# A change to a kernel

A Trainium2 kernel in Tile. Each change is traced through the code before it is run; then its result is given, and at the end why.

## The inputs

From the reference program:

~~~python
kernel_name = 'mk_sandwich_d1_jaxref_r4_c457a6'
~~~

The reference program's inputs, by name, type and shape:

~~~text
L0_attn_x: float32 [1, 4096, 256]
L0_attn_w_attn: float32 [768, 256]
L0_attn_b_attn: float32 [768]
L0_attn_la_attn: float32 [32, 256]
L0_attn_lb_attn: float32 [768, 32]
L0_attn_w_proj: float32 [256, 256]
L0_attn_b_proj: float32 [256]
L0_attn_la_proj: float32 [32, 256]
L0_attn_lb_proj: float32 [256, 32]
L0_ffn_qweights: int32 [6, 256, 256]
L0_ffn_scales: float32 [6, 256, 16]
L0_ffn_biases: float32 [6, 256]
L0_ffn_lora_a: float32 [6, 32, 256]
L0_ffn_lora_b: float32 [6, 256, 32]
L0_ffn_ln_gamma: float32 [3, 256]
L0_ffn_ln_beta: float32 [3, 256]
~~~

## The kernel

This version passes the check below.

~~~python
from contextlib import ExitStack
from itertools import chain
import concourse.bass as bass
import concourse.tile as tile
from concourse import mybir
from concourse._compat import with_exitstack
from concourse.bass import ds, ts
from concourse.masks import make_identity
F32 = mybir.dt.float32
I32 = mybir.dt.int32
F32R = mybir.dt.float32r
AF = mybir.ActivationFunctionType
ALU = mybir.AluOpType
AX = mybir.AxisListType
PSUM = bass.MemoryType.PSUM
DRAM = bass.MemoryType.DRAM
P = 128
NEG = -3.0e38
EPS = 1e-5
LEAD = 5
@with_exitstack
def tile_layer(
    ctx: ExitStack,
    tc: tile.TileContext,
    x: bass.AP,
    w_attn_t: bass.AP,
    b_attn: bass.AP,
    la_attn: bass.AP,
    lb_attn_t: bass.AP,
    w_proj_t: bass.AP,
    b_proj: bass.AP,
    la_proj: bass.AP,
    lb_proj_t: bass.AP,
    qweights: bass.AP,
    scales: bass.AP,
    biases: bass.AP,
    lora_a: bass.AP,
    lora_b_t: bass.AP,
    ln_gamma: bass.AP,
    ln_beta: bass.AP,
    out: bass.AP,
):
    nc = tc.nc
    T, C = x.shape
    H, HD, R = 16, 16, 32
    G = H // 4
    CH = 512
    NT = CH // P
    NCH = T // CH
    NC = C // P
    NB = ln_gamma.shape[0]
    GS = C // scales.shape[2]
    VW = HD + 1
    LORA_SCALE = 0.5
    SM_SCALE = 1.0 / 4.0
    const = ctx.enter_context(tc.tile_pool(name="const", bufs=1))
    small = ctx.enter_context(tc.tile_pool(name="small", bufs=3))
    dram = ctx.enter_context(tc.tile_pool(name="dram", bufs=1, space=DRAM))
    first = ctx.enter_context(ExitStack())
    kv = first.enter_context(tc.tile_pool(name="kv", bufs=1))
    work = first.enter_context(tc.tile_pool(name="work", bufs=2))
    stacks = first.enter_context(tc.tile_pool(name="stacks", bufs=2))
    ps_sc = first.enter_context(tc.tile_pool(name="ps_sc", bufs=3, space=PSUM))
    ps_av = first.enter_context(tc.tile_pool(name="ps_av", bufs=1, space=PSUM))
    ps_m = first.enter_context(tc.tile_pool(name="ps_m", bufs=1, space=PSUM))
    def misc():
        return ps_m.tile([P, 512], F32, tag="misc", name="misc")
    def stage(shape, dtype=F32):
        return work.tile(shape, dtype, tag="p", name="stage", bufs=4)
    ident = const.tile([P, P], F32, name="ident")
    make_identity(nc, ident)
    mask = const.tile([P, 1, P], F32, name="mask")
    nc.gpsimd.memset(mask, 0.0)
    nc.gpsimd.affine_select(
        out=mask[:, 0, :],
        in_=mask[:, 0, :],
        pattern=[[-1, P]],
        compare_op=ALU.is_ge,
        fill=NEG,
        base=0,
        channel_multiplier=1,
    )
    neg_half = const.tile([P, NT], F32, name="neg_half")
    nc.gpsimd.memset(neg_half, -0.5)
    maxima = [const.tile([P, NT, 2, HD * 4], F32, name=f"maxima{i}") for i in range(2)]
    for t in maxima:
        nc.gpsimd.memset(t, 0.0)
    ones = const.tile([P, 2, P], F32R, name="ones")
    xs = {}
    def load_x(ch):
        xs[ch] = work.tile([P, NT, C], F32, tag="x", name="x_sb", bufs=2)
        nc.sync.dma_start(xs[ch], x[ts(ch, CH), :].rearrange("(t p) c -> p t c", p=P))
    load_x(0)
    la_a = work.tile([R, 2, C], F32, tag="y", name="la_a", bufs=2)
    nc.scalar.dma_start(la_a[:, 0, :], la_attn)
    nc.scalar.dma_start(la_a[:, 1, :], la_proj)
    nc.vector.tensor_scalar(la_a, la_a, LORA_SCALE, None, ALU.mult)
    lb_a = work.tile([R, 4 * C], F32, tag="tok", name="lb_a", bufs=2)
    nc.scalar.dma_start(lb_a[:, 0 : 3 * C], lb_attn_t)
    nc.scalar.dma_start(lb_a[:, 3 * C :], lb_proj_t)
    w_qkv = const.tile([P, NC, 3 * C], F32, name="w_qkv")
    w_p = const.tile([P, NC, C], F32, name="w_p")
    for i in range(4):
        raw = stage([P, NC, C])
        src = w_proj_t if i == 3 else w_attn_t[:, ts(i, C)]
        nc.scalar.dma_start(raw, src.rearrange("(c p) o -> p c o", p=P))
        for c in range(NC):
            ps = misc()[:, :C]
            nc.tensor.matmul(
                ps,
                lhsT=la_a[:, i // 3, ts(c, P)],
                rhs=lb_a[:, ts(i, C)],
                start=True,
                stop=True,
            )
            dst = w_p[:, c, :] if i == 3 else w_qkv[:, c, ts(i, C)]
            nc.vector.tensor_tensor(dst, ps, raw[:, c, :], ALU.add)
    b_rows = work.tile([8, P], F32, tag="o", name="b_rows", bufs=2)
    nc.gpsimd.memset(b_rows, 0.0)
    nc.scalar.dma_start(b_rows[0:4, :], b_attn[0 : 2 * C].rearrange("(i p) -> i p", p=P))
    b_qk = const.tile([P, 4], F32, name="b_qk")
    ps = misc()
    nc.tensor.transpose(ps[:, :4], b_rows[0:4, :], ident[:4, :4])
    nc.vector.tensor_copy(b_qk, ps[:, :4])
    where = const.tile([P, 2], F32, name="where")
    picks = ident.rearrange("p (i q) -> p i q", i=2)
    for p in range(2):
        nc.vector.tensor_reduce(
            where[:, p : p + 1], picks[:, :, ds(2 * p, 2)], AX.XY, ALU.add
        )
    nc.vector.tensor_copy(ones, where.rearrange("p (a b) -> p a b", b=1).to_broadcast([P, 2, P]))
    b_v = const.tile([P, C], F32, name="b_v")
    nc.scalar.dma_start(b_v, b_attn[ds(2 * C, C)].partition_broadcast(P))
    b_p = const.tile([P, 1, C], F32, name="b_p")
    nc.scalar.dma_start(b_p[:, 0, :], b_proj.partition_broadcast(P))
    b_f1 = const.tile([P, NB, C], F32, name="b_f1")
    for b in range(NB):
        nc.scalar.dma_start(b_f1[:, b, :], biases[2 * b].partition_broadcast(P))
    f_rows = work.tile([3 * NB, C], F32, tag="xnT", name="f_rows", bufs=2)
    nc.scalar.dma_start(f_rows[0:NB, :], ln_gamma)
    nc.scalar.dma_start(f_rows[NB : 2 * NB, :], ln_beta)
    for b in range(NB):
        nc.scalar.dma_start(f_rows[2 * NB + b : 2 * NB + b + 1, :], biases[2 * b + 1 : 2 * b + 2, :])
    f_vecs = const.tile([P, NC, 3 * NB], F32, name="f_vecs")
    ps = misc()
    for c in range(NC):
        nc.tensor.transpose(
            ps[:, ts(c, 3 * NB)], f_rows[:, ts(c, P)], ident[: 3 * NB, : 3 * NB]
        )
    nc.vector.tensor_copy(f_vecs.rearrange("p c n -> p (c n)"), ps[:, : NC * 3 * NB])
    w_f = [const.tile([P, NC, C], F32, name=f"w_f{i}") for i in range(2 * NB)]
    def ffn_weight(i):
        raw = stage([P, NC, C], I32)
        nc.sync.dma_start(raw, qweights[i].rearrange("(c p) d -> p c d", p=P))
        sc = small.tile([P, NC * C // GS, 1], F32, tag="sc", name="sc", bufs=2)
        for c in range(NC):
            n = C // GS
            nc.sync.dma_start(sc[:, ts(c, n), 0], scales[i, ts(c, P), :])
        lab = work.tile([R, 2, C], F32, tag="y", name="lab", bufs=2)
        nc.sync.dma_start(lab[:, 0, :], lora_a[i])
        nc.sync.dma_start(lab[:, 1, :], lora_b_t[i])
        w = stage([P, NC * C // GS, GS])
        nc.gpsimd.tensor_scalar(
            w.rearrange("p g e -> p (g e)"),
            raw.rearrange("p c d -> p (c d)"),
            1.0 / 7.5,
            -1.0,
            ALU.mult,
            ALU.add,
        )
        nc.gpsimd.tensor_tensor(w, w, sc.to_broadcast([P, NC * C // GS, GS]), ALU.mult)
        wv = w.rearrange("p (c g) e -> p c (g e)", c=NC)
        yield
        for c in range(NC):
            ps = misc()[:, :C]
            nc.tensor.matmul(
                ps, lhsT=lab[:, 0, ts(c, P)], rhs=lab[:, 1, :], start=True, stop=False
            )
            for o in range(NC):
                nc.tensor.matmul(
                    ps[:, ts(o, P)],
                    lhsT=wv[:, o, ts(c, P)],
                    rhs=ident,
                    start=False,
                    stop=o == NC - 1,
                )
            nc.scalar.copy(w_f[i][:, c, :], ps)
            yield
    def row_stats(src):
        st = small.tile([P, NT, 6], F32, tag="st", name="st")
        mv = small.tile([P, NT, 2], F32, tag="mv", name="mv")
        for t in range(NT):
            nc.vector.bn_stats(st[:, t, :], src[:, t, :])
            nc.vector.bn_aggr(mv[:, t, :], st[:, t, :])
        rstd = small.tile([P, NT], F32, tag="rstd", name="rstd")
        nc.vector.tensor_scalar(rstd, mv[:, :, 1], EPS, None, ALU.add)
        nc.gpsimd.tensor_tensor(rstd, rstd, neg_half, ALU.pow)
        return mv, rstd
    def normalize(dst, src, mv, rstd):
        for t in range(NT):
            nc.vector.tensor_scalar(
                dst[:, t, :],
                src[:, t, :],
                mv[:, t, 0:1],
                rstd[:, t : t + 1],
                ALU.subtract,
                ALU.mult,
            )
    def to_features(src, c):
        ps = misc()
        for t in range(NT):
            nc.tensor.transpose(ps[:, ts(t, P)], src[:, t, ts(c, P)], ident)
        return ps
    def tok():
        return work.tile([P, NT, C], F32, tag="tok", name="tok", bufs=2)
    vs, ys = {}, {}
    kds, qds, qss, kss = {}, {}, {}, {}
    def project(xnT, i, dst):
        for f in range(NC):
            halves = [
                work.tile([P, CH], F32R, tag=f"half{n}", name=f"half{n}", bufs=2) for n in range(2)
            ]
            ps = misc()
            for c in range(NC):
                nc.tensor.matmul(
                    ps,
                    lhsT=w_qkv[:, c, ds(i * C + f * P, P)],
                    rhs=xnT[:, c, :],
                    start=c == 0,
                    stop=c == NC - 1,
                )
            bias = b_qk[:, 2 * i + f : 2 * i + f + 1]
            nc.scalar.activation(halves[0], ps, AF.Identity, bias=bias, scale=1.0)
            nc.vector.scalar_tensor_tensor(
                halves[1],
                ps,
                bias,
                halves[0].bitcast(F32),
                ALU.add,
                ALU.subtract,
            )
            rows = dst.rearrange("(h r d) t -> h d r t", r=4, d=HD)
            for h in range(P // HD):
                to = rows[f * P // HD + h]
                for n in range(2):
                    half = halves[n].bitcast(F32)[ts(h, HD), :].rearrange("d (r t) -> d r t", r=1)
                    nc.sync.dma_start(
                        (to[:, n::2, :] if i else to[:, ts(n, 2), :]).bitcast(F32),
                        half.to_broadcast([HD, 2, CH]),
                    )
            yield
    def fetch(tag, src, g, bufs):
        t = stacks.tile([P, 2, CH], F32R, tag=tag, name=tag, bufs=bufs)
        nc.sync.dma_start(
            t.bitcast(F32), src.rearrange("(g p r) t -> g r p t", g=G, p=2)[g].bitcast(F32)
        )
        return t
    def prep(ch):
        if ch not in xs:
            load_x(ch)
        mv, rstd = row_stats(xs[ch])
        yield
        xn = tok()
        normalize(xn, xs[ch], mv, rstd)
        yield
        xnT = work.tile([P, NC, CH], F32, tag="xnT", name="xnT", bufs=2)
        for c in range(NC):
            nc.scalar.copy(xnT[:, c, :], to_features(xn, c))
            yield
        qds[ch] = dram.tile([4 * C, CH], F32R, tag="qd", name="qd", bufs=2)
        kds[ch] = dram.tile([4 * C, CH], F32R, name=f"kd{ch}")
        vs[ch] = kv.tile([P, NT, H * VW + HD], F32, name=f"v{ch}")
        yield from project(xnT, 0, qds[ch])
        yield from project(xnT, 1, kds[ch])
        v = vs[ch]
        heads = v[:, :, : H * VW].rearrange("p t (h e) -> p t h e", e=VW)
        nc.gpsimd.memset(heads[:, :, :, HD : HD + 1], 1.0)
        nc.gpsimd.memset(v[:, :, H * VW :], 0.0)
        for t0 in range(0, NT, 2):
            ps = misc().rearrange("p (t o) -> p t o", t=2)
            for i in range(2):
                for c in range(NC):
                    nc.tensor.matmul(
                        ps[:, i, :],
                        lhsT=xnT[:, c, ts(t0 + i, P)],
                        rhs=w_qkv[:, c, 2 * C :],
                        start=c == 0,
                        stop=c == NC - 1,
                    )
            for i in range(2):
                nc.vector.tensor_tensor(
                    heads[:, t0 + i, :, 0:HD],
                    ps[:, i, :].rearrange("p (h d) -> p h d", d=HD),
                    b_v.rearrange("p (h d) -> p h d", d=HD),
                    ALU.add,
                )
            yield
    mss = {}
    def maxima_of(ch, g):
        qs = qss[ch, g] = fetch("qs", qds[ch], g, 3)
        ks = kss[ch, g] = {}
        parts = small.tile([P, NT, 4, NCH], F32, tag="parts", name="parts", bufs=2)
        for kc in [ch, *range(ch)]:
            ks[kc] = fetch("ks", kds[kc], g, 12)
            for t in range(NT):
                w = CH if kc < ch else (t + 1) * P
                for pair in range(2):
                    ps = ps_sc.tile([P, 2, 512], F32, tag="sc", name="sc_max")
                    for i in range(2):
                        rows = ds(64 * i, 64)
                        nc.tensor.matmul(
                            ps[:, i, :w],
                            lhsT=qs[rows, pair, ts(t, P)],
                            rhs=ks[kc][rows, pair, :w],
                            start=True,
                            stop=True,
                        )
                    if kc == ch:
                        nc.vector.tensor_tensor(
                            ps[:, :, ts(t, P)],
                            ps[:, :, ts(t, P)],
                            mask.to_broadcast([P, 2, P]),
                            ALU.add,
                        )
                    nc.vector.tensor_reduce(
                        parts[:, t, 2 * pair : 2 * pair + 2, kc], ps[:, :, :w], AX.X, ALU.max
                    )
                    if (kc, t, pair) != (max(ch - 1, 0), NT - 1, 1):
                        yield
        top = small.tile([P, NT, 4], F32, tag="top", name="top", bufs=2)
        nc.vector.tensor_reduce(
            top.rearrange("p t j -> p (t j)"),
            parts.rearrange("p t j k -> p (t j) k")[:, :, : ch + 1],
            AX.X,
            ALU.max,
            negate=True,
        )
        high = small.tile([P, NT, 4], F32R, tag="high", name="high", bufs=2)
        nc.vector.tensor_copy(high, top)
        m = maxima[(ch * G + g) % 2]
        for pair in range(2):
            for n in range(2):
                dst = m[:, :, :, 2 * pair + n]
                a = top[:, :, ds(2 * pair, 2)]
                h = high.bitcast(F32)[:, :, ds(2 * pair, 2)]
                if n == 0:
                    nc.vector.tensor_copy(dst, h)
                else:
                    nc.vector.tensor_tensor(dst, a, h, ALU.subtract)
        yield
    def spread_maxima(ch, g):
        m = maxima[(ch * G + g) % 2]
        ps = misc()
        for t in range(NT):
            nc.tensor.transpose(
                ps[:, ts(t, P)], m[:, t, :, :].rearrange("p i e -> p (i e)"), ident
            )
        ms = work.tile([P, CH], F32R, tag="ms", name="ms", bufs=2)
        nc.vector.tensor_copy(ms, ps)
        mss[ch, g] = ms
    avs, outs, yds = {}, {}, {}
    def key_tiles(ch):
        return [*range(NT * ch, NT * (ch + 1)), *range(NT * ch)]
    def first_query(ch, kt):
        return max(0, kt - NT * ch) * P
    def scores(ch, g, kt, pair):
        qs, ks, ms = qss[ch, g], kss[ch, g], mss[ch, g]
        c0 = first_query(ch, kt)
        ps = ps_sc.tile([P, 2, 512], F32, tag="sc", name="sc_exp")
        for i in range(2):
            rows = ds(64 * i, 64)
            nc.tensor.matmul(
                ps[:, i, c0:],
                lhsT=ks[kt // NT][rows, pair, ts(kt % NT, P)],
                rhs=qs[rows, pair, c0:],
                start=True,
                stop=False,
            )
        for i in range(2):
            rows = ds(64 * i, 64)
            nc.tensor.matmul(
                ps[:, i, c0:],
                lhsT=ones[rows, pair, :],
                rhs=ms[rows, c0:],
                start=False,
                stop=True,
            )
        pr = work.tile([P, 2, CH], F32, tag="p", name="probs", bufs=4)
        nc.scalar.activation(pr[:, :, c0:], ps[:, :, c0:], AF.Exp, scale=SM_SCALE)
        if kt >= NT * ch:
            nc.gpsimd.affine_select(
                out=pr[:, :, ds(c0, P)],
                in_=pr[:, :, ds(c0, P)],
                pattern=[[0, 2], [1, P]],
                compare_op=ALU.is_ge,
                fill=0.0,
                base=0,
                channel_multiplier=-1,
            )
        return pr
    def values(ch, g, kt, probs, a=0, b=2):
        order = key_tiles(ch)
        if kt == order[0]:
            avs[ch, g] = ps_av.tile([P, CH], F32, tag="av", name="av")
        av = avs[ch, g]
        c0 = first_query(ch, kt)
        lo, hi = (c0 + i * (CH - c0) // 2 for i in (a, b))
        for j in range(4):
            nc.tensor.matmul(
                av[ts(j, 32), lo:hi],
                lhsT=vs[kt // NT][:, kt % NT, ds((4 * g + j) * VW, 32)],
                rhs=probs[j // 2][:, j % 2, lo:hi],
                start=kt == order[0],
                stop=kt == order[-1],
            )
        if kt == order[-1] and b == 2:
            o = outs[ch, g] = work.tile([P, CH], F32, tag="o", name="o", bufs=2)
            nc.scalar.copy(o, avs.pop((ch, g)))
    def finish(ch, g):
        o = outs.pop((ch, g))
        ps = misc()
        for t in range(NT):
            nc.tensor.transpose(ps[:, ts(t, P)], o[:, ts(t, P)], ident)
        rows = ps.rearrange("p (t j e) -> p t j e", t=NT, e=32)
        rden = small.tile([P, NT, 4, 1], F32, tag="rden", name="rden", bufs=2)
        nc.vector.reciprocal(rden, rows[:, :, :, HD : HD + 1])
        if g == 0:
            ys[ch] = work.tile([P, NT, C], F32, tag="y", name="y", bufs=2)
        nc.vector.tensor_tensor(
            ys[ch][:, :, ts(g, 4 * HD)].rearrange("p t (j d) -> p t j d", d=HD),
            rows[:, :, :, 0:HD],
            rden.to_broadcast([P, NT, 4, HD]),
            ALU.mult,
        )
        if g == G - 1:
            yds[ch] = dram.tile([P, NT, C], F32, name=f"yd{ch}")
            nc.sync.dma_start(yds[ch], ys.pop(ch))
    def tail(ch, work, psum):
        def banks():
            return psum.tile([P, 2, 512], F32, tag="ps", name="ps")
        def tok(name):
            return work.tile([P, NT, C], F32, tag=name, name=name)
        def features(name, src):
            ps = banks()
            for c in range(NC):
                for t in range(NT):
                    nc.tensor.transpose(ps[:, c, ts(t, P)], src[:, t, ts(c, P)], ident)
            return ps
        def linear(srcT, w):
            ps = banks().rearrange("p b (t o) -> p (b t) o", t=2)
            for t in range(NT):
                for c in range(NC):
                    nc.tensor.matmul(
                        ps[:, t, :],
                        lhsT=srcT[:, c, ts(t, P)],
                        rhs=w[:, c, :],
                        start=c == 0,
                        stop=c == NC - 1,
                    )
            return ps
        def fm():
            return work.tile([P, NC, CH], F32, tag="fm", name="fm")
        y = tok("y")
        nc.sync.dma_start(y, yds[ch])
        xt = tok("xt")
        nc.sync.dma_start(xt, x[ts(ch, CH), :].rearrange("(t p) c -> p t c", p=P))
        yT = fm()
        nc.scalar.copy(yT, features("yT", y))
        yield
        a = tok("u")
        nc.vector.tensor_tensor(a, linear(yT, w_p), b_p.to_broadcast([P, NT, C]), ALU.add)
        normalize(a, a, *row_stats(a))
        nc.gpsimd.tensor_tensor(xt, xt, a, ALU.add)
        yield
        h = tok("y")
        normalize(h, xt, *row_stats(xt))
        hT = work.tile([P, NC, CH], F32, tag="hT", name="hT")
        nc.scalar.copy(hT, features("hT", h))
        yield
        for b in range(NB):
            u = tok("u")
            nc.vector.tensor_tensor(
                u,
                linear(hT, w_f[2 * b]),
                b_f1[:, b : b + 1, :].to_broadcast([P, NT, C]),
                ALU.add,
            )
            normalize(u, u, *row_stats(u))
            yield
            gT = fm()
            ps = features("uT", u)
            for c in range(NC):
                nc.scalar.activation(
                    gT[:, c, :],
                    ps[:, c, :],
                    AF.Gelu,
                    bias=f_vecs[:, c, NB + b : NB + b + 1],
                    scale=f_vecs[:, c, b : b + 1],
                )
            yield
            ps = banks()
            for o in range(NC):
                for c in range(NC):
                    nc.tensor.matmul(
                        ps[:, o, :],
                        lhsT=w_f[2 * b + 1][:, c, ts(o, P)],
                        rhs=gT[:, c, :],
                        start=c == 0,
                        stop=c == NC - 1,
                    )
            for o in range(NC):
                nc.vector.scalar_tensor_tensor(
                    hT[:, o, :],
                    ps[:, o, :],
                    f_vecs[:, o, 2 * NB + b : 2 * NB + b + 1],
                    hT[:, o, :],
                    ALU.add,
                    ALU.add,
                )
            yield
        z = tok("u")
        ps = banks().rearrange("p b (t c) -> p (b t) c", t=2)
        for t in range(NT):
            for c in range(NC):
                nc.tensor.transpose(ps[:, t, ts(c, P)], hT[:, c, ts(t, P)], ident)
        nc.scalar.copy(z, ps)
        normalize(z, z, *row_stats(z))
        nc.gpsimd.tensor_tensor(z, z, xt, ALU.add)
        nc.sync.dma_start(out[ts(ch, CH), :].rearrange("(t p) c -> p t c", p=P), z)
    def run(steps):
        for _ in steps:
            pass
    run(prep(0))
    groups = [(ch, g) for ch in range(NCH) for g in range(G)]
    begin = [0]
    for ch, _ in groups:
        begin.append(begin[-1] + 2 * NT * (ch + 1))
    dues = []
    for n, (ch, g) in enumerate(groups):
        since, until = (max(0, begin[i] - LEAD) if i >= 0 else 0 for i in (n - 1, n))
        steps = 2 * NT * (ch + 1)
        dues += [since + i * (until - since) // steps for i in range(steps)]
    stream = chain.from_iterable(maxima_of(*group) for group in groups)
    with tc.manual_schedule(engines={mybir.EngineType.PE}):
        made = 0
        def maxima_until(half):
            nonlocal made
            while made < len(dues) and dues[made] <= half:
                next(stream)
                made += 1
        for _ in range(2 * NT):
            next(stream)
            made += 1
        spread_maxima(0, 0)
        waiting = None
        for n, (ch, g) in enumerate(groups):
            nk = NT * (ch + 1)
            if g == 0:
                others, due, done = iter(()), 0, 0
                if ch + 1 < NCH:
                    others = prep(ch + 1)
                    due = 11
                if 1 <= ch <= 2 * NB:
                    others = chain(others, ffn_weight(ch - 1))
                    due += 3
                turns = G * nk - nk - LEAD
            for i, kt in enumerate(key_tiles(ch)):
                half = begin[n] + 2 * i
                now = due * min(g * nk + i + 1, turns) // turns - done
                done += now
                whole = now or waiting is None or i < 2 or waiting[2] in range(NT * ch, nk)
                probs = [scores(ch, g, kt, 0)]
                if whole and i:
                    probs.append(scores(ch, g, kt, 1))
                maxima_until(half)
                if waiting:
                    values(*waiting, 0, 2 if whole else 1)
                if i == 2 and n:
                    finish(*groups[n - 1])
                if len(probs) < 2:
                    probs.append(scores(ch, g, kt, 1))
                maxima_until(half + 1)
                if not whole:
                    values(*waiting, 1, 2)
                for _ in range(now):
                    next(others, None)
                if i == nk - 2 and n + 1 < len(groups):
                    spread_maxima(*groups[n + 1])
                waiting = (ch, g, kt, probs)
        values(*waiting)
        finish(*groups[-1])
    first.close()
    wide = 4
    work = ctx.enter_context(tc.tile_pool(name="wide", bufs=wide))
    psum = ctx.enter_context(tc.tile_pool(name="ps", bufs=4, space=PSUM))
    with tc.manual_schedule(engines={mybir.EngineType.PE}):
        queue = [tail(ch, work, psum) for ch in range(NCH)]
        active, turn = [], 0
        while queue or active:
            if queue and len(active) < wide and turn % 4 == 0:
                active.append(queue.pop(0))
            turn += 1
            for steps in list(active):
                if next(steps, "end") == "end":
                    active.remove(steps)
_SHAPE = (1, 4096, 256)
def kernel(**inputs):
    import concourse.bacc as bacc
    import numpy as np
    from concourse.bass_utils import run_bass_kernel_spmd
    a = {k.split("_", 2)[2]: np.asarray(v) for k, v in inputs.items()}
    given = {
        "x": a["x"].reshape(_SHAPE[1:]),
        "w_attn_t": a["w_attn"].T,
        "b_attn": a["b_attn"],
        "la_attn": a["la_attn"],
        "lb_attn_t": a["lb_attn"].T,
        "w_proj_t": a["w_proj"].T,
        "b_proj": a["b_proj"],
        "la_proj": a["la_proj"],
        "lb_proj_t": a["lb_proj"].T,
        "qweights": a["qweights"],
        "scales": a["scales"],
        "biases": a["biases"],
        "lora_a": a["lora_a"],
        "lora_b_t": a["lora_b"].transpose(0, 2, 1),
        "ln_gamma": a["ln_gamma"],
        "ln_beta": a["ln_beta"],
    }
    nc = bacc.Bacc("TRN2", target_bir_lowering=False, num_devices=1)
    arrays, args = {}, []
    for name, v in given.items():
        v = np.ascontiguousarray(v)
        arrays[f"in_{name}_dram"] = v
        args.append(
            nc.dram_tensor(
                f"in_{name}_dram", v.shape, mybir.dt.from_np(v.dtype), kind="ExternalInput"
            ).ap()
        )
    args.append(nc.dram_tensor("out_dram", _SHAPE[1:], F32, kind="ExternalOutput").ap())
    with tile.TileContext(nc) as tc:
        tile_layer(tc, *args)
    r = run_bass_kernel_spmd(nc, [arrays], core_ids=[0])
    return r.results[0]["out_dram"].reshape(_SHAPE)
~~~

## The check

Each version is built for the chip and then run in the instruction-level simulator with its race detector on. The run must end, and the outputs must be finite and agree with the reference within bounds. A version can fail by a data race, a semaphore race, a deadlock, NaN or inf, wrong values, a read of memory that it has not written, or a refusal by the build. The simulator fills memory that was never written with NaN and refuses most reads of bytes that still belong to an earlier tile. Tile gives a tile its slot at its first write; tiles of one tag take their slots in the order in which the code first writes them, while other ready work may be reordered; a deadlock over slots is found when the kernel is built. The race detector takes semaphore waits and drains, with what follows from them, as order. Queue order serves between TensorE's matmuls and transposes, except in the row-tile case below; on another engine it does not order a compute instruction's write after an earlier compute instruction's read, whatever the distance. It also counts as data races, when nothing orders them, two engines on one PSUM bank and 32-partition quadrant, reads included; two matmuls from different row tiles of one tiling mode into one bank and quadrant; and two Pool instructions in which different Q7 cores both read or both write the same 16 partitions, the cores being counted from each operand's start partition. A wait on an engine's compute instruction covers its earlier compute instructions. Most reads of SBUF or PSUM bytes last written under another tensor's name are refused, padding included.

## Change 1, to the kernel above

~~~diff
--- before.py
+++ after.py
@@ -66,7 +66,7 @@
     def misc():
         return ps_m.tile([P, 512], F32, tag="misc", name="misc")
     def stage(shape, dtype=F32):
-        return work.tile(shape, dtype, tag="p", name="stage", bufs=4)
+        return work.tile(shape, dtype, tag="p", name="stage", bufs=6)
     ident = const.tile([P, P], F32, name="ident")
     make_identity(nc, ident)
     mask = const.tile([P, 1, P], F32, name="mask")
@@ -385,7 +385,7 @@
                 start=False,
                 stop=True,
             )
-        pr = work.tile([P, 2, CH], F32, tag="p", name="probs", bufs=4)
+        pr = work.tile([P, 2, CH], F32, tag="p", name="probs", bufs=6)
         nc.scalar.activation(pr[:, :, c0:], ps[:, :, c0:], AF.Exp, scale=SM_SCALE)
         if kt >= NT * ch:
             nc.gpsimd.affine_select(
@@ -398,22 +398,20 @@
                 channel_multiplier=-1,
             )
         return pr
-    def values(ch, g, kt, probs, a=0, b=2):
+    def values(ch, g, kt, probs, lo, hi):
         order = key_tiles(ch)
         if kt == order[0]:
             avs[ch, g] = ps_av.tile([P, CH], F32, tag="av", name="av")
         av = avs[ch, g]
-        c0 = first_query(ch, kt)
-        lo, hi = (c0 + i * (CH - c0) // 2 for i in (a, b))
         for j in range(4):
             nc.tensor.matmul(
                 av[ts(j, 32), lo:hi],
                 lhsT=vs[kt // NT][:, kt % NT, ds((4 * g + j) * VW, 32)],
                 rhs=probs[j // 2][:, j % 2, lo:hi],
                 start=kt == order[0],
-                stop=kt == order[-1],
-            )
-        if kt == order[-1] and b == 2:
+                stop=kt == order[-1] and hi == CH,
+            )
+        if kt == order[-1] and hi == CH:
             o = outs[ch, g] = work.tile([P, CH], F32, tag="o", name="o", bufs=2)
             nc.scalar.copy(o, avs.pop((ch, g)))
     def finish(ch, g):
@@ -542,17 +540,53 @@
         dues += [since + i * (until - since) // steps for i in range(steps)]
     stream = chain.from_iterable(maxima_of(*group) for group in groups)
     with tc.manual_schedule(engines={mybir.EngineType.PE}):
-        made = 0
+        made, fills, run = 0, 0, 0
+        jobs, small_steps, others, pending = [], [], iter(()), 0
+        def next_values(columns):
+            while jobs and columns > 0 and jobs[0][0] <= fills:
+                _, ch, g, kt, probs, lo = jobs.pop(0)
+                hi = CH if kt == NT * ch else min(CH, lo + columns)
+                values(ch, g, kt, probs, lo, hi)
+                columns -= hi - lo
+                if hi < CH:
+                    jobs.insert(0, (0, ch, g, kt, probs, hi))
+                elif kt == key_tiles(ch)[-1]:
+                    small_steps.append((fills + 4, finish, (ch, g)))
+        def used():
+            nonlocal fills, run, pending
+            fills += 1
+            run += 1
+            if run < 3:
+                return
+            run = 0
+            behind = sum(CH - job[-1] for job in jobs)
+            done = True
+            if pending > 0:
+                next(others, None)
+                pending -= 1
+            elif small_steps and small_steps[0][0] <= fills:
+                _, step, group = small_steps.pop(0)
+                step(*group)
+            else:
+                done = False
+            late = behind > 3 * CH // 2 or len(jobs) > 2
+            if not done or late:
+                next_values(CH if late else 3 * CH // 4)
         def maxima_until(half):
             nonlocal made
             while made < len(dues) and dues[made] <= half:
                 next(stream)
                 made += 1
+                if made in ends:
+                    small_steps.append((fills + 4, spread_maxima, groups[ends[made]]))
+                used()
+        ends = {}
+        for n, (ch, _) in enumerate(groups):
+            ends[sum(2 * NT * (c + 1) for c, _ in groups[: n + 1])] = n
         for _ in range(2 * NT):
             next(stream)
             made += 1
         spread_maxima(0, 0)
-        waiting = None
         for n, (ch, g) in enumerate(groups):
             nk = NT * (ch + 1)
             if g == 0:
@@ -564,31 +598,31 @@
                     others = chain(others, ffn_weight(ch - 1))
                     due += 3
                 turns = G * nk - nk - LEAD
+            for late in [job for job in small_steps if job[2] == (ch, g)]:
+                small_steps.remove(late)
+                late[1](*late[2])
             for i, kt in enumerate(key_tiles(ch)):
-                half = begin[n] + 2 * i
                 now = due * min(g * nk + i + 1, turns) // turns - done
                 done += now
-                whole = now or waiting is None or i < 2 or waiting[2] in range(NT * ch, nk)
-                probs = [scores(ch, g, kt, 0)]
-                if whole and i:
-                    probs.append(scores(ch, g, kt, 1))
-                maxima_until(half)
-                if waiting:
-                    values(*waiting, 0, 2 if whole else 1)
-                if i == 2 and n:
-                    finish(*groups[n - 1])
-                if len(probs) < 2:
-                    probs.append(scores(ch, g, kt, 1))
-                maxima_until(half + 1)
-                if not whole:
-                    values(*waiting, 1, 2)
-                for _ in range(now):
+                pending += now
+                probs = []
+                while len(jobs) > 2:
+                    next_values(CH)
+                for pair in range(2):
+                    probs.append(scores(ch, g, kt, pair))
+                    if pair:
+                        jobs.append((fills + 3, ch, g, kt, probs, first_query(ch, kt)))
+                    used()
+                    maxima_until(begin[n] + 2 * i + pair)
+            if g == G - 2 and pending:
+                for _ in range(pending):
                     next(others, None)
-                if i == nk - 2 and n + 1 < len(groups):
-                    spread_maxima(*groups[n + 1])
-                waiting = (ch, g, kt, probs)
-        values(*waiting)
-        finish(*groups[-1])
+                pending = 0
+        while jobs:
+            fills += 3
+            next_values(CH)
+        for _, step, group in small_steps:
+            step(*group)
     first.close()
     wide = 4
     work = ctx.enter_context(tc.tile_pool(name="wide", bufs=wide))
~~~

### Trace

1. Hunks in order.
 - `stage` and `probs`: tag "p" goes from bufs=4 to 6.
 - `values`: takes explicit columns `lo, hi`; `stop` and the copy to tag "o" are keyed on `hi == CH`. It touches the one `ps_av` bank.
 - New state `jobs`, `small_steps`, `pending`, `fills`, `run`, with `next_values` and `used`.
 - `maxima_until`: queues `spread_maxima` (tag "ms", misc bank) through `ends`.
 - Group start: flushes the spread of that group.
 - Main loop: queues value jobs, flushes `pending` after g=2, drains jobs and small steps at the end.

2. Space. Tag "p" holds at most [2,512] fp32 = 4096 B, so growth is 8 KiB. The pool "work" is x 8192, y 8192, tok 8192, p 24576, o 4096, xnT 8192, half0 and half1 8192, ms 4096 = 73728 B. Stacks are 15 × 4096 = 61440, kv 8 × 4608 = 36864, small about 2 KB, const about 26.8 KB for NB=2 and about 32 KB for NB=3. The total is near 201 to 206 KB. The Trainium skill's SBUF page gives about 208 KiB usable (212992 B), so more than 5 KiB remains. PSUM stays 3×2+1+1 = 8 banks.

3. Names. `made, fills, run = 0, 0, 0` rebinds the function `run`, whose only call, `run(prep(0))`, comes earlier. `used` declares `nonlocal fills, run, pending`; `others` is read through the closure and rebound outside. `ends` is filled before `maxima_until` is first called. The `late` inside `used` is local to it.

4. Accumulation in `av`. The first tile of a group has kt == NT*ch, so `hi = CH` and c0 = 0: each of the four quadrants gets one start matmul over 512 columns. By the Trainium skill's PSUM page, start clears the bits over the bank in the written quadrants, and later pieces add where the bit is set. Pieces such as 128:512 or 0:384 then 384:512 cover each column once per kt, because the remainder job starts at `hi`. After a start job, `columns` is at or below 0 and the loop ends. Sums are complete.

5. Does the narrower `stop` matter? `last_mm` behaves as 0x0 on the chip. For ch=0 the last kt is 3, writing only 384:512, so no matmul with `stop` wrote columns 0:128 before either. The copy follows the final piece on TensorE and reads the whole tile after it. The job queue is FIFO, so the next group's `av` is created only after `avs.pop`.

6. Can the Python loop `while len(jobs) > 2: next_values(CH)` spin? A job appended at F is due at F+3. Two more jobs arrive at F+2 and F+4 or later, and a `used()` follows, so the head is due. The final drain adds 3 to `fills` each trip. Both end.

7. Is prep(1) done before maxima of (1,0)? For ch=0, turns = 12-5 = 7 and the `now` values are 1,2,1,2,1,2,2. Dues of group 1 are 0,0,0,1,1,1,2,2; fills stand at 8 after kt0, 13 after kt1, then 4 per kt. Service comes at fills 3, 9, 12, 15, 18, 21, 24, 27, 30, 33, 36. Calls 5 to 8 (the q and k projections) finish by fill 27. The first due of group (1,0) is 19, reached at fill 44. All 11 calls are over, so `qds[1]`, `kds[1]` and `vs[1]` exist and their writes precede the fetch. Later chunks have lower rates (ch=1: 14 over 19 kts, at least one service per kt), finishing within kt 19 of the 24 before group 3, ahead of its five-half lead.

8. Does each group have its `ms`? Maxima of group n end five halves before begin[n], and the spread enters `small_steps` with `groups[ends[made]]`. If `pending` starves it, the group-start loop runs it before `scores`. ms(2) is asked for near half 10, after group 0's scores at half 7, so two slots suffice. `maxima[n%2]` is rewritten by n+2 only after spread n: n=1 is flushed by kt4, n=3 writes at half 18.

9. Can `finish` be starved until tag "o" (2 slots) locks? finish(0,0) is queued near kt5. Pending work is over at fill 36, so it goes at about 39. Group (0,1) ends its jobs near kt9, its finish follows soon after, and o(2) finds a slot. In ch≥1 services run at 4/3 per kt against at most 0.74 arrivals. FIFO order also creates `ys[ch]` at g=0 first.

10. Tag "p" with the ffn weight. Call 11 allocates `raw` and `w`; calls 12 and 13 read `w` on TensorE. If call 11 and call 12 fell in one kt with two jobs and pair 0 held, 5+2 = 7 tiles would meet 6 slots with the releasing values behind call 12 in TensorE order. Can that occur? For ch=1, 14*k//19 reaches 11 at k=15, 12 at k=17, 13 at k=18. Every kt has at least 4 fills and thus one service, so no backlog joins them. At k=17 the jobs older than `raw` are at most kt 15's two tiles, plus `raw` and `w`: 4. Larger ch spaces them further.

11. With `w` held, two jobs (4 tiles) and both pairs want 7 slots. The pair-1 exp then waits, holding one of three `sc` slots. TensorE goes on through maxima in the other two, then the `while` loop or the late branch runs `values` for the oldest job, whose probs are written. That frees two slots. If three jobs stand when call 11 comes, the late branch consumes the head, leaving 4+2 = 6, which fits.

12. "ks" with 12 slots at ch=7: tile j of the next group reuses tile j-4 of the current, scored about three tiles earlier, even after the five-half lead. Scores and maxima keep their relative order to within one key tile. Tag "y": ys(ch) plus one `lab` is 2.

13. End: jobs drain, the last finish queues and runs, `yds[7]` is written before the tail reads it. No operand changes engine or memory, and Tile supplies the waits.

14. Weighing: the riskiest place is `w` and queued probs sharing six slots against a fixed TensorE order. It is closed by `while len(jobs) > 2` and the spacing of `now`. No fault was found; the forecast is a pass, with residual risk in slot timing.

Verdict before the run: it passes the check (chance of passing: 82 in 100).

### Result

The version passed the check. It also gave the right result on a Trainium2 chip.

## Why change 1 passed

A near version deadlocked:

~~~text
DeadlockException: Deadlock detected!
Tile probs_18695 (needed by I-18696, InstActivation from kernel.py::389) is waiting for a slot of tag 'p' of pool 'work' (bufs=6); all of that tag's slots are held by probs_18637, probs_18649, probs_18657, probs_18665, probs_18679, probs_18687.
Tile sc_exp_18716 (needed by I-18717, InstMatmult from kernel.py::372) is waiting for a slot of tag 'sc' of pool 'ps_sc' (bufs=3); all of that tag's slots are held by sc_exp_18690, sc_exp_18702, sc_exp_18709.
If the tiles on a line above must be live at the same time, raise bufs= for their tag or give some of them another tag.
  line 672, in kernel: with tile.TileContext(nc) as tc:
~~~

From that version to this one:

~~~diff
--- before.py
+++ after.py
@@ -410,5 +410,5 @@
                 rhs=probs[j // 2][:, j % 2, lo:hi],
                 start=kt == order[0],
-                stop=kt == order[-1],
+                stop=kt == order[-1] and hi == CH,
             )
         if kt == order[-1] and hi == CH:
@@ -570,6 +570,7 @@
             else:
                 done = False
-            if not done or behind > 3 * CH // 2:
-                next_values(384 if behind <= 3 * CH // 2 else 512)
+            late = behind > 3 * CH // 2 or len(jobs) > 2
+            if not done or late:
+                next_values(CH if late else 3 * CH // 4)
         def maxima_until(half):
             nonlocal made
@@ -606,4 +607,6 @@
                 pending += now
                 probs = []
+                while len(jobs) > 2:
+                    next_values(CH)
                 for pair in range(2):
                     probs.append(scores(ch, g, kt, pair))
~~~

The weakest place is the six slots of tag "p". Each queued job holds two probs tiles, and TensorE order is fixed by `manual_schedule`, so scores for a fourth tile issued behind three unconsumed jobs need a seventh slot.

The near version judged backlog by columns alone, `behind > 3 * CH // 2`. Diagonal tiles of 384, 256 and 128 columns sum to exactly 768, which is not late, yet fill six slots. In the last group no maxima remain, so a key tile adds two fills while service comes every third. Even 512 columns per service then trail full tiles of 512.

The message fits: six probs hold tag "p", `probs_18695` waits, and `sc_exp_18690` stays in its PSUM slot. The even spacing of 7 from `sc_exp_18702` through `sc_exp_18716` suggests consecutive scores with no `values` between. Which key tiles these were is likely but not named.

The new lines count jobs. `late = ... or len(jobs) > 2` serves sooner, and `while len(jobs) > 2: next_values(CH)` stands before every pair of scores, so at most two jobs (four tiles) precede the new two. With `w` held, those six probs would make seven tiles. The pair-1 exp then waits in its `sc` slot while maxima use the other two, until a later `values` frees two slots. The spacing of `now` keeps a backlog from joining the calls that read `w`. The rule comes from the code and the builder's message. The separate roles of the two guards were not run.

The trace in hindsight. Steps 11 and 14 decided it, naming six slots against fixed TensorE order and closing with the `while`. They framed the risk around `w`, while the near version's fault needs no `w`: three queued jobs, and further scores that fill the three `sc` slots before any `values`, are enough.
Step 9 is false: "In ch≥1 services run at 4/3 per kt". Group (7,3) has no maxima left, so it makes 2 fills and 2/3 service per key tile.
Step 11's "TensorE goes on through maxima in the other two" holds where it is said, with `w` held: that is only in ch 1 to 2 * NB, where maxima remain. It does not cover group (7,3), where only further scores can fill the `sc` slots. The near version's three held `sc_exp` tiles have that form.
The diagonal sum of 768 against the strict test was never computed.
The pass settles the doubt over slot timing. Steps 2, 7 and 8 recount correctly.

To carry over. When a change queues consumers behind a fixed TensorE order, bound the queue in the pool slots it holds, not in columns, and count it for narrow diagonal tiles and for the last group, where the interleaved work has run out.
